# A change to a kernel

A Trainium2 kernel in raw Bass. Each change is traced through the code before it is run; then its result is given, and at the end why.

## The inputs

From the reference program:

~~~python
kernel_name = 'mk_prb_d1_jaxref_r4_4aa810'
~~~

The reference program's inputs, by name, type and shape:

~~~text
L0_attn_hidden_states: float32 [4, 1024, 512]
L0_attn_Wq: float32 [512, 2048]
L0_attn_bq: float32 [2048]
L0_attn_Wcmp: float32 [512, 1]
L0_attn_bcmp: float32 [1]
L0_attn_Wk: float32 [512, 128]
L0_attn_bk: float32 [128]
L0_attn_Wv: float32 [512, 128]
L0_attn_bv: float32 [128]
L0_attn_Wlk: float32 [512, 2048]
L0_attn_blk: float32 [2048]
L0_attn_Wlv: float32 [512, 2048]
L0_attn_blv: float32 [2048]
L0_attn_qn_w: float32 [128]
L0_attn_kn_w: float32 [128]
L0_attn_Wo: float32 [2048, 512]
L0_attn_bo: float32 [512]
L0_ffn_input2: float32 [512, 512]
L0_ffn_scale: float32 []
L0_ffn_scale1: float32 []
~~~

## The kernel

This version passes the check below. Parts that the changes do not touch are left out, as marked.

~~~python
from contextlib import ExitStack
import concourse.bass as bass
from concourse import mybir
F32 = mybir.dt.float32
F32R = mybir.dt.float32r
BF16 = mybir.dt.bfloat16
F8 = mybir.dt.float8e4
ALU = mybir.AluOpType
ACT = mybir.ActivationFunctionType
NB, SEQ, HID, NH, D = 4, 1024, 512, 16, 128
NT = SEQ // 128
KT = HID // 128
NG = NH // 2
NU = NB * NG * NT
NTT = NB * NT
NEG = -1e30
GONE = -3e38
BIG = 3.4e38
RMS_EPS = 128 * 1e-6
SQD = float(D) ** 0.5
# ... lines 21 to 33 stand in the diff
).split()
def units_of(u):
    return [u] if u % 8 == 0 else [u, u - 1] if u % 2 == 0 else [u - 1, u]
def width(u):
    return 32 * (u % 8 + 1)
def nloc(u):
    return 128 if u % 8 == 0 else 256
def pblocks(u):
    return ([0] if u % 8 == 0 else [0, 1]) + ([2] if u % 8 < 4 else [2, 3])
def unit_at(s, lag):
# ... lines 44 to 64 stand in the diff
def ffn_at(s, lag):
    for t in range(NTT):
        if ffn_base(t) + lag == s:
            return t
    return None
def weight_chunks():
# ... lines 71 to 80 stand in the diff
for _q, (_kind, _, _c, _) in enumerate(CHUNKS):
    LANDED.append((LANDED[_q - 2] if _q >= 2 else 0) + (2 if _kind == "w" and _c < 4 else 1))
def w_index(gi, c):
    return gi * 6 + c
def o_index(gi, c):
    return gi * 2 + c
def build(nc, x, Wq, bq, Wcmp, bcmp, Wk, bk, Wv, bv, Wlk, blk, Wlv, blv, qnw, knw, Wo, bo,
          W2, sc0, sc1, consts, tabs, ctabs, out):
    ctx = ExitStack()
    def sb(name, shape, dt=F32):
        return ctx.enter_context(nc.sbuf_tensor(name, shape, dt))
    def ps(name, shape):
        return ctx.enter_context(nc.psum_tensor(name, shape, F32))
    with ctx:
        S = {name: ctx.enter_context(nc.semaphore("s_" + name)) for name in SIGNALS}
# ... lines 96 to 102 left out
        wl = sb("wl", [128, 2, KT, 768], F32R)
        woh = sb("woh", [128, 2, 512], F32R)
        wol = sb("wol", [128, 2, 512], F32R)
        acc = sb("acc", [128, NT, 512])
# ... lines 107 to 109 left out
        raw = sb("raw", [128, 2, 2, 2, 128])
        t1 = sb("t1", [128, 2, 2, 64])
        t2 = sb("t2", [128, 2, 2, 64])
        tA = sb("tA", [128, 2, NT, 64])
        tB = sb("tB", [128, 2, NT, 64])
        cA = sb("cA", [128, 2, 64])
# ... lines 116 to 123 stand in the diff
        ckh = sb("ckh", [128, 256], F32R)
        ckl = sb("ckl", [128, 256], F32R)
        cv = sb("cv", [128, 2, 2, 128])
        xt = sb("xt", [128, XR, 512])
        q8 = sb("q8", [128, QR, 512], BF16)
# ... lines 129 to 131 left out
        qb = sb("qb", [128, 512], BF16)
        qn = sb("qn", [128, 512], BF16)
        w2q = sb("w2q", [128, KT, 512], BF16)
        et = sb("et", [128, KT, 128])
        wkv = sb("wkv", [128, KT, 256])
        bkv = sb("bkv", [1, 256])
        ckr = sb("ckr", [128, 128])
        ct = sb("ct", [128, 2, 64])
        wcb = sb("wcb", [128, 512])
        bob = sb("bob", [128, 512])
# ... lines 142 to 148 stand in the diff
        dg = sb("dg", [128, 128])
        eg = sb("eg", [128, 2, 128])
        wm = sb("wm", [128, 32])
        sm = sb("sm", [128, 16])
# ... lines 153 to 155 left out
        ss = sb("ss", [128, 4, 4])
        r4 = sb("r4", [128, 4, 4])
        ngr = sb("ngr", [128, 4, 2])
        mm = sb("mm", [128, 4, 2, 9])
        nm = sb("nm", [128, 4, 2, 2])
        su = sb("su", [128, 4, 2, 2])
        rs = sb("rs", [128, 4, 2, 2])
# ... lines 163 to 169 left out
        bVC = ps("bVC", [128, 512])
        bT = ps("bT", [128, 512])
        bS2 = ctx.enter_context(nc.psum_tensor("bS", [128, 2, 512], F32))
        bS = [bS2[:, 0], bS2[:, 1]]
        bP = [ps("bP0", [128, 512]), ps("bP1", [128, 512])]
        bY = ps("bY", [128, 512])
        ident = cst[:, C_ID:C_ID + 128]
        def flat(ap):
            return ap.rearrange("p a b c -> p (a b c)")
        def pair(ap):
            return ap.rearrange("p a b -> p (a b)")
        def f32(ap):
            return ap.bitcast(F32)
# ... lines 183 to 207 left out
        def run_sync(e):
# ... lines 209 to 272 left out
            def store(u):
                b, i = u // 64, u % 8
                if b == 0:
                    e.wait_ge(S["bo0"], i + 1)
                else:
                    e.wait_ge(S["acc"], u + 1)
                e.dma_start(out[b, i * 128:(i + 1) * 128, :], acc[:, i, :]).then_inc(S["d_o%d" % i], 16)
# ... lines 280 to 308 left out
            load_acc(7)
            e.dma_start(bob[:, :], bc(bo, 512)).then_inc(S["d_3"], 16)
            e.dma_start(blT[:, :], blv.rearrange("(h d) -> d h", d=128),
# ... lines 312 to 324 stand in the diff
                if u2 is not None and (u2 // 8) % 8 == 7 and u2 + 8 < NU:
                    fetch_x(u2 // 64 * 8 + 8 + u2 % 8)
                while qnext < len(CHUNKS) and CHUNKS[qnext][3] <= s + 1:
                    load_chunk(qnext)
                    qnext += 1
                if s % 8 == 6 and 0 < s // 8 + 1 < NU // 8:
# ... lines 331 to 333 left out
                t = ffn_at(s, 5)
                if t is not None and t >= 8:
                    park_ini(t)
# ... lines 337 to 342 stand in the diff
            free = {"T": None, "Y": None, "V": None}
            def x_there(u):
                if u < 8:
                    e.wait_ge(S["lo_x"], u + 1)
                elif u // 8 % NG == 0:
                    e.wait_ge(S["d_r%d" % (u % 8)], 32 * (u // 64))
            def proj_qk(u, half):
                gi, i, w = u // 8, u % 8, u // 8 % 2
# ... lines 351 to 356 left out
                for kt in (0, 1) if half == 0 else (2, 3):
# ... lines 358 to 361 left out
                    last = e.matmul(bQK[:, :], al, b, start=False, stop=kt == 3)
                if half == 1:
                    last.then_inc(S["qk"], 1)
            def proj_v(u):
                gi, i, w = u // 8, u % 8, u // 8 % 2
# ... lines 367 to 371 left out
                for kt in range(KT):
# ... lines 373 to 376 left out
                    last = e.matmul(bVC[:, 0:256], al, b, start=False, stop=kt == KT - 1)
                last.then_inc(S["v"], 1)
            def tr(u):
# ... lines 380 to 382 left out
                for k in range(4):
                    last = e.transpose(bT[:, k * 128:(k + 1) * 128], raw[:, u % 2, k // 2, k % 2, :], ident)
                last.then_inc(S["tr"], 1)
                free["T"] = ("lo_qk", u + 1)
            def scores(u, h):
                b, i, C = u // 64, u % 8, width(u)
                if h == 0:
                    e.wait_ge(S["lo_qk"], u + 1)
                    if u == 0:
# ... lines 392 to 399 stand in the diff
                q_, ql_ = qkh[:, h, 0, :], qkl[:, h, 0, :]
                kh = qkh[:, h, 1:5, :].rearrange("p a c -> p (a c)")[:, 0:n]
                kl = qkl[:, h, 1:5, :].rearrange("p a c -> p (a c)")[:, 0:n]
                e.matmul(bS[h][:, 0:n], q_, kh, start=True, stop=False)
                e.matmul(bS[h][:, 0:n], q_, kl, start=False, stop=False)
                e.matmul(bS[h][:, 0:n], ql_, kh, start=False, stop=True).then_inc(S["s"], 1)
            def turn_p(u, h):
                a = 2 * u + h
                e.wait_ge(S["norm"], a + 1)
                if a >= 2:
                    e.wait_ge(S["p"], a - 1)
                for n, k in enumerate(pblocks(u)):
                    last = e.transpose(bP[h][:, n * 128:(n + 1) * 128], P[:, u % 2, h, k * 128:(k + 1) * 128], ident)
                last.then_inc(S["pt"], 1)
            def values(u, h):
                b, i = u // 64, u % 8
                ts_ = units_of(u)
                if h == 0:
                    e.wait_ge(S["p"], 2 * u + 2)
                    e.wait_ge(S["put_v"], min(u + 3, NU))
                    if i % 4 == 0:
                        e.wait_ge(S["css"], 2 * b + i // 4 + 1)
                    for n in range(i // 4 + 1):
                        c = slice((len(ts_) + n) * 128, (len(ts_) + n + 1) * 128)
                        e.matmul(bVC[:, 256:512], cv[:, b % 2, n, :], pt[:, :, c], start=n == 0, stop=False)
                dst = bVC[:, 256 + h * 128:384 + h * 128]
                for n, t in enumerate(ts_):
                    last = e.matmul(dst, v_[:, t % 4, h, :], pt[:, h, n * 128:(n + 1) * 128],
                                    start=False, stop=n == len(ts_) - 1 and h == 1)
                last.then_inc(S["c"], 1)
                free["V"] = u + 1
            def out_proj(u, h):
                if h == 0:
                    e.wait_ge(S["lo_c"], u + 1)
                    e.wait_ge(S[free["Y"][0]], free["Y"][1])
                    if u % 8 == 0:
                        e.wait_ge(S["wolo"], o_index(u // 8, 1) + 1)
                a, al = ch[:, u % 2, h, :], cl[:, u % 2, h, :]
                e.matmul(bY[:, :], a, woh[:, h, :], start=h == 0, stop=False)
                e.matmul(bY[:, :], a, wol[:, h, :], start=False, stop=False)
                last = e.matmul(bY[:, :], al, woh[:, h, :], start=False, stop=h == 1)
                if h == 1:
                    last.then_inc(S["wo"], 1)
                    free["Y"] = ("acc", u + 1)
            def turn_x(t):
# ... lines 445 to 447 left out
                for kt in range(KT):
                    last = e.transpose(bT[:, kt * 128:(kt + 1) * 128], xt[:, t % XR, kt * 128:(kt + 1) * 128], ident)
# ... lines 450 to 478 left out
            def ffn(t):
                e.wait_ge(S["q8"], 4 + ffn_pos(t) + 1)
                e.wait_ge(S[free["Y"][0]], free["Y"][1])
                for kt in range(KT):
                    last = e.matmul(bY[:, :], q8[:, ffn_pos(t) % QR, kt * 128:(kt + 1) * 128], w2q[:, kt, :],
# ... lines 484 to 486 left out
            def blv_out(g):
                e.wait_ge(S["wolo"], o_index(g, 1) + 1)
# ... lines 489 to 491 left out
                for h in range(2):
                    a, al = (w[:, 2 * g + h:2 * g + h + 1].broadcast_to([128, 128]) for w in (blh, bll))
                    e.matmul(bY[:, :], a, woh[:, h, :], start=h == 0, stop=False)
                    e.matmul(bY[:, :], a, wol[:, h, :], start=False, stop=False)
                    last = e.matmul(bY[:, :], al, woh[:, h, :], start=False, stop=h == 1)
                last.then_inc(S["bw"], 1)
# ... lines 498 to 511 stand in the diff
                    scores(u2, 1)
                if ffn_at(s, 3) is not None:
                    ffn(ffn_at(s, 3))
                if u4 is not None:
                    values(u4, 0)
                    values(u4, 1)
                if u0 is not None:
# ... lines 519 to 530 stand in the diff
                    entries(tile_at(s, "et"))
                if tile_at(s, "turn") is not None:
                    turn_x(tile_at(s, "turn"))
        def run_scalar(e):
# ... lines 535 to 540 left out
            def put_p(u, h):
                n = len(pblocks(u)) * 128
                e.wait_ge(S["pt"], 2 * u + h + 1)
                if u >= 1:
                    e.wait_ge(S["c"], 2 * (u - 1) + h + 1)
                e.activation(pt[:, h, 0:n], bP[h][:, 0:n], ACT.Copy).then_inc(S["p"], 1)
# ... lines 547 to 560 stand in the diff
                last.then_inc(S["kscale"], 1)
            def exp_l(u, h):
                pl = P[:, u % 2, h, 0:nloc(u)]
# ... lines 564 to 577 stand in the diff
                    e.wait_ge(S["c"], 2 * (u - 3) + 2)
                e.activation(pair(v_[:, u % 4]), bVC[:, 0:256], ACT.Copy).then_inc(S["put_v"], 1)
            def hi_c(u):
# ... lines 581 to 583 left out
                e.activation(pair(ch[:, u % 2]), bVC[:, 256:512], ACT.Copy).then_inc(S["hi_c"], 1)
            def hi_wo(q):
                gi, c = CHUNKS[q][1:3]
                e.wait_ge(S["d_w%d" % (q % 2)], 16 * LANDED[q])
                if gi >= 1:
                    e.wait_ge(S["wo"], 8 * gi)
                e.activation(woh[:, c, :], wr[:, q % 2, :], ACT.Copy).then_inc(S["wohi"], 1)
            def hi_x(t):
# ... lines 592 to 594 left out
                dst = xh[:, t] if t < 8 else xsh[:, :, :]
# ... lines 596 to 614 left out
            def put_et(t):
                e.wait_ge(S["et"], t + 1)
                if t >= 4:
                    e.wait_ge(S["kv"], t // 4)
                e.activation(et[:, :, (t % 4) * 32:(t % 4 + 1) * 32], bY[:, 0:128].rearrange("p (k c) -> p k c", k=KT),
                             ACT.Copy).then_inc(S["put_et"], 1)
            def put_kv(k):
                b = k // 2
                e.wait_ge(S["kv"], k + 1)
                if k >= 1:
                    e.wait_ge(S["ct"], k)
                    e.wait_ge(S["css"], k)
                e.activation(ckr[:, :], bY[:, 0:128], ACT.Copy)
# ... lines 628 to 639 stand in the diff
                    src = bT[:, 0:128].unsqueeze(1).broadcast_to([128, 2, 128])
                else:
                    dst, src = ckh[:, c], bT[:, 0:128]
                e.activation(dst, src, ACT.Copy).then_inc(S["hi_ck"], 1)
            e.wait_ge(S["isc"], 1)
            for s in range(FIRST, LAST):
# ... lines 646 to 679 stand in the diff
                    hi_ck(block_at(s, "hi"))
                if block_at(s, "put") is not None:
                    put_kv(block_at(s, "put"))
                if 1 <= s <= KT:
                    cast_w2(s - 1)
        def run_vector(e):
            def put_qk(u):
# ... lines 687 to 691 left out
                e.tensor_tensor(flat(raw[:, u % 2]), bQK[:, :], flat(br[:, u // 8 % 2]), ALU.add).then_inc(S["raw"], 1)
            def rope_a(u):
                e.wait_ge(S["raw"], u + 1)
                if u >= 1:
                    e.wait_ge(S["add"], u)
                else:
# ... lines 698 to 712 stand in the diff
                e.wait_ge(S["t2"], u + 1)
                e.tensor_tensor(raw[:, u % 2, :, :, 0:64], t1[:, :, :, :], t2[:, :, :, :],
                                ALU.add).then_inc(S["add"], 1)
            def lo_qk(u):
                e.wait_ge(S["hi_qk"], u + 1)
                e.tensor_tensor(qk_of(qkl, u), bT[:, :].rearrange("p (h k c) -> p h k c", h=2, k=2),
                                f32(qk_of(qkh, u)), ALU.subtract).then_inc(S["lo_qk"], 1)
            def neg_r(u):
                e.wait_ge(S["r4"], u + 1)
                e.tensor_scalar(ngr[:, u % 4], r4[:, u % 4, 0:4:2], -1.0, None, ALU.mult,
                                ALU.bypass).then_inc(S["ngr"], 1)
            def mask_cmp(u):
                d_ = bS2[:, :, 256 + width(u) - 32:256 + width(u)]
# ... lines 726 to 737 left out
            def neg_max(u):
                m = mm[:, u % 4, :, 0:9:8]
                e.wait_ge(S["m8"], 2 * u + 2)
                e.wait_ge(S["ttr"], 2 * u + 2)
                if u % 8 == 0:
                    e.wait_ge(S["ngr"], u // 8 + 1)
                    by, first, r = NEG / 10, ALU.max, ngr[:, u % 4]
                else:
                    e.wait_ge(S["r4"], u + 1)
                    by, first, r = -1.0, ALU.mult, r4[:, u % 4, 0:4:2]
                e.scalar_tensor_tensor(out=nm[:, u % 4], in0=m, scalar=by, in1=r.unsqueeze(2).broadcast_to([128, 2, 2]),
# ... lines 749 to 770 stand in the diff
                e.reciprocal(rs[:, u % 4], (su if u % 8 else rs)[:, u % 4]).then_inc(S["rs"], 1)
            def lo_c(u):
                e.wait_ge(S["hi_c"], u + 1)
                e.tensor_tensor(pair(cl[:, u % 2]), bVC[:, 256:512], f32(pair(ch[:, u % 2])),
                                ALU.subtract).then_inc(S["lo_c"], 1)
            def add_out(u):
                a = acc[:, u % 8, :]
                e.wait_ge(S["wo"], u + 1)
                if (u // 8) % 8 != 0:
                    e.wait_ge(S["acc"], u - 7)
                elif u < 64:
# ... lines 782 to 788 stand in the diff
                gi, c = CHUNKS[q][1:3]
                e.wait_ge(S["wohi"], o_index(gi, c) + 1)
                e.tensor_tensor(wol[:, c, :], wr[:, q % 2, :], f32(woh[:, c, :]), ALU.subtract).then_inc(S["wolo"], 1)
            def norm_stats(t):
                rows_loaded(e, t)
                if t >= 2:
                    e.wait_ge(S["xn"], t - 1)
                e.bn_stats(st[:, t % 2, 0:6], rows(t)).then_inc(S["bs"], 1)
                e.wait_ge(S["bs"], t + 1)
                e.bn_aggr(st[:, t % 2, 6:8], st[:, t % 2, 0:6]).then_inc(S["ba"], 1)
                e.wait_ge(S["ba"], t + 1)
                e.tensor_scalar(st[:, t % 2, 8:9], st[:, t % 2, 7:8], 1e-5, None, ALU.add, ALU.bypass).then_inc(S["xv"], 1)
            def normalise(t):
                xs = xt[:, t % XR, :]
                e.wait_ge(S["rstd"], t + 1)
                if t >= XR:
                    e.wait_ge(S["et"], t - XR + 1)
                e.tensor_scalar(xs, rows(t), st[:, t % 2, 6:7], st[:, t % 2, 9:10], ALU.subtract, ALU.mult).then_inc(S["xn"], 1)
                e.wait_ge(S["xn"], t + 1)
                e.tensor_tensor_reduce(junkd[:, :], xs, wcb[:, :], 1.0, 0.0, ALU.mult, ALU.add,
                                       smt[:, t % 2, 0:1]).then_inc(S["wl"], 1)
                e.wait_ge(S["wl"], t + 1)
                if t >= 2:
                    e.wait_ge(S["ew"], t - 1)
                e.tensor_scalar(smt[:, t % 2, 2:3], smt[:, t % 2, 0:1], bcm[:, 0:1], None, ALU.add, ALU.bypass).then_inc(S["wlb"], 1)
                e.wait_ge(S["wlb"], t + 1)
                if t >= 1:
                    e.wait_ge(S["bc"], t)
                e.tensor_scalar(dg[:, :], ident, smt[:, t % 2, 2:3], None, ALU.mult, ALU.bypass).then_inc(S["dg"], 1)
            def lo_x(t):
                hi, lo = (xh[:, t], xl[:, t]) if t < 8 else (xsh[:, :, :], xsl[:, :, :])
                e.wait_ge(S["b8"], t + 1)
                if t >= 9:
                    e.wait_ge(S["d_xs"], 32 * (t - 8))
                e.tensor_tensor(pair(lo), bT[:, :], f32(pair(hi)), ALU.subtract).then_inc(S["lo_x"], 1)
# ... lines 824 to 842 left out
                e.tensor_scalar(qb[:, :], b, 120.0, -120.0, ALU.min, ALU.max).then_inc(S["qb"], 1)
                e.wait_ge(S["qb"], n + 1)
                e.tensor_tensor(qb[:, :], b, qb[:, :], ALU.subtract).then_inc(S["qd"], 1)
            def rejoin(n):
                dst = w2q[:, n, :] if n < KT else q8[:, (n - KT) % QR, :]
# ... lines 848 to 852 left out
            def weights4(t):
# ... lines 854 to 856 left out
                e.tensor_tensor(smt[:, t % 2, 11:12], smt[:, t % 2, 10:11], smt[:, t % 2, 5:6], ALU.mult).then_inc(S["wtok"], 1)
                e.wait_ge(S["wtok"], t + 1)
                if t >= 1:
                    e.wait_ge(S["et"], t)
                e.tensor_scalar(wm[:, :], cst[:, C_SEL:C_SEL + 32], smt[:, t % 2, 11:12], None, ALU.mult,
                                ALU.bypass).then_inc(S["wm"], 1)
            def init(t, s):
                a = rows(t)
# ... lines 865 to 871 stand in the diff
                                       op1=ALU.add).then_inc(S["init"], 1)
            def rope_ck(k):
                e.wait_ge(S["css"], k + 1)
                e.tensor_scalar(sm[:, 13:14], sm[:, 12:13], RMS_EPS, None, ALU.add, ALU.bypass).then_inc(S["cke"], 1)
                if k == 0:
                    e.wait_ge(S["tab"], 1)
                e.tensor_tensor(ct[:, 0, :], ckr[:, 0:64], cA[:, k % 2, :], ALU.mult)
                e.tensor_tensor(ct[:, 1, 0:32], ckr[:, 32:64], cB[:, k % 2, 0:32], ALU.mult)
                e.tensor_tensor(ct[:, 1, 32:64], ckr[:, 0:32], cB[:, k % 2, 32:64], ALU.mult).then_inc(S["cm"], 1)
# ... lines 881 to 888 left out
            def lo_ck(k):
                e.wait_ge(S["hi_ck"], k + 1)
                if k < 2:
                    lo, hi = qkl[:, :, 3 + k, :], qkh[:, :, 3 + k, :]
                    src = bT[:, 0:128].unsqueeze(1).broadcast_to([128, 2, 128])
                else:
                    c = slice((k % 2) * 128, (k % 2 + 1) * 128)
                    lo, hi, src = ckl[:, c], ckh[:, c], bT[:, 0:128]
                e.tensor_tensor(lo, src, f32(hi), ALU.subtract).then_inc(S["lo_ck"], 1)
            def tables():
                b8_ = [128, NT, 64]
                e.wait_ge(S["d_t"], 16 * 10)
                for j in range(2):
# ... lines 902 to 906 left out
                    for k in range(2):
                        d_, s_ = slice(32 * k, 32 * k + 32), slice(32 - 32 * k, 64 - 32 * k)
# ... lines 909 to 912 left out
                for k in range(2):
                    d_, s_ = slice(32 * k, 32 * k + 32), slice(32 - 32 * k, 64 - 32 * k)
                    e.tensor_tensor(cB[:, :, d_], cB[:, :, d_], w[:, s_].unsqueeze(1).broadcast_to([128, 2, 32]),
                                    ALU.mult)
                e.tensor_tensor(wqk[:, :], wrow[:, 64:128], wrow[:, 192:256], ALU.mult).then_inc(S["tab"], 1)
            def bias_row(g):
                e.wait_ge(S["bw"], g + 1)
                if g:
                    e.wait_ge(S["bo2"], g)
                e.tensor_tensor(bob[:, :], bob[:, :], bY[:, :], ALU.add).then_inc(S["bo2"], 1)
            e.wait_ge(S["d_c"], 16 * 5)
            e.tensor_scalar(isc[:, 2:4], isc[:, 0:2], 0.5, None, ALU.mult, ALU.bypass)
            e.reciprocal(sm[:, 14:16], isc[:, 0:2]).then_inc(S["rsc"], 1)
# ... lines 926 to 976 stand in the diff
                    if c[0] == "o" and c[3] == s:
# ... lines 978 to 987 stand in the diff
                    rejoin(KT + ffn_pos(ffn_at(s, 1)))
                if 2 <= s < 2 + KT:
                    excess(s - 2)
                    rejoin(s - 2)
                if s == 2 - AHEAD:
                    tables()
                if s == 0:
                    e.wait_ge(S["d_3"], 32)
                    e.tensor_scalar(blT[:, :], blT[:, :], 0.5, None, ALU.mult, ALU.bypass).then_inc(S["blh"], 1)
# ... lines 997 to 999 left out
                    e.tensor_tensor(bll[:, :], blT[:, :], f32(blh[:, :]), ALU.subtract).then_inc(S["bl"], 1)
        def run_gpsimd(e):
            def power_qk(u):
# ... lines 1003 to 1008 stand in the diff
                e.wait_ge(S["xv"], t + 1)
                e.tensor_tensor(st[:, t % 2, 9:10], st[:, t % 2, 8:9], mh[:, 0:1], ALU.pow).then_inc(S["rstd"], 1)
# ... lines 1011 to 1016 stand in the diff
                    if u >= 2:
                        e.wait_ge(S["pt"], 2 * (u - 2) + 2)
                    e.memset(P[:, u % 2, :, 256 + C:256 + top_], 0.0)
# ... lines 1020 to 1025 stand in the diff
                e.wait_ge(S["raw"], u + 1)
                if u >= 1:
                    e.wait_ge(S["add"], u)
                else:
                    e.wait_ge(S["tab"], 1)
                for k in range(2):
                    d_, s_ = slice(32 * k, 32 * k + 32), slice(32 - 32 * k, 64 - 32 * k)
                    last = e.tensor_tensor(t2[:, :, :, d_], raw[:, u % 2, :, :, s_],
                                           tB[:, :, u % 8, d_].unsqueeze(1).broadcast_to([128, 2, 2, 32]), ALU.mult)
                last.then_inc(S["t2"], 1)
            def split(q):
                _, gi, c, _ = CHUNKS[q]
                h_, l_, src = w_parts(q)
                e.wait_ge(S["d_w%d" % (q % 2)], 16 * LANDED[q])
                if gi >= 2:
                    e.wait_ge(S["qk"], 8 * (gi - 1))
                    e.wait_ge(S["v"], 8 * (gi - 1))
                e.tensor_scalar(h_, src, 1.0, 1.0, ALU.mult, ALU.mult).then_inc(S["sh"], 1)
                e.wait_ge(S["sh"], w_index(gi, c) + 1)
                e.tensor_tensor(l_, src, f32(h_), ALU.subtract).then_inc(S["split"], 1)
            def add_bo(t):
                a = acc[:, t % 8, :]
                if t < 8:
                    e.wait_ge(S["acc"], 56 + t + 1)
                    e.wait_ge(S["bo2"], NG)
                else:
                    e.wait_ge(S["d_a%d" % (t % 8)], 16 * (t // 8 + 1))
                e.tensor_tensor(a, a, bob[:, :], ALU.add).then_inc(S["bo0" if t < 8 else "bo"], 1)
            def quant_nan(n):
                dst = w2q[:, n, :] if n < KT else q8[:, (n - KT) % QR, :]
                e.wait_ge(S["qs"], n + 1)
                if n:
                    e.wait_ge(S["q8"], n)
# ... lines 1059 to 1070 stand in the diff
            e.memset(onef[:, :], 1.0)
            e.memset(mh[:, :], -0.5).then_inc(S["ones"], 1)
# ... lines 1073 to 1102 stand in the diff
            run_sync(e)
        @block.tensor
        def _(e):
            run_tensor(e)
# ... lines 1107 to 1131 left out
        both = np.stack([np.concatenate([co, co], 1), np.concatenate([-si, si], 1)])
# ... lines 1133 to 1136 left out
def kernel(**inputs):
# ... lines 1138 to 1146 left out
    for name, v in given.items():
# ... lines 1148 to 1150 left out
        args.append(nc.dram_tensor("in_" + name, a.shape, mybir.dt.from_np(a.dtype), kind="ExternalInput").ap())
# ... lines 1152 to 1155 left out
~~~

## The check

Each version is built for the chip and then run in the instruction-level simulator with its race detector on. The run must end, and the outputs must be finite and agree with the reference within bounds. A version can fail by a data race, a semaphore race, a deadlock, NaN or inf, wrong values, a read of memory that it has not written, or a refusal by the build. The simulator fills memory that was never written with NaN and refuses most reads of bytes that still belong to an earlier tile.

## Change 1, to the kernel above

~~~diff
--- before.py
+++ after.py
@@ -21,13 +21,13 @@
 XR, QR = 2, 2
 C_ID, C_MK, C_MG, C_SEL, C_M32, C_N = 0, 128, 512, 640, 672, 704
 AHEAD = 6
-FIRST, LAST = -AHEAD, NU + 5
+FIRST, LAST = -AHEAD, NU + 6
 SIGNALS = (
     "tr qk v s pt c wo xt bc et kv ct ff bw "
     "kscale hi_qk p sq el es put_v hi_c wohi hi_x b8 ew put_et css hi_ck c8 "
-    "lo_qk stt rs raw t1 krest veps add ngr mc m8 ttr mr nm lo_c acc wolo bs ba xv xn wl wlb dg lo_x "
+    "lo_qk rs raw t1 krest veps add ngr mc m8 ttr mr nm lo_c acc wolo bs ba xv xn wl wlb dg lo_x "
     "eg neg re wtok wm init cke cm crest cadd cks lo_ck blh bl bo2 rsc isc wk tab rs0 "
-    "r4 rstd ckp norm t2 sh split bo bo0 ones newck old qb qd qs qn q8 "
+    "r4 rstd ckp norm t2 sh split bo bo0 ones newck old e8 s8 sub sqs qb qd qs qn q8 "
     "d_c d_3 d_t d_w0 d_w1 d_b0 d_b1 d_xs d_i0 d_i1 d_is "
     "d_r0 d_r1 d_r2 d_r3 d_r4 d_r5 d_r6 d_r7 "
     "d_a0 d_a1 d_a2 d_a3 d_a4 d_a5 d_a6 d_a7 d_o0 d_o1 d_o2 d_o3 d_o4 d_o5 d_o6 d_o7"
@@ -44,21 +44,21 @@
     return s - lag if 0 <= s - lag < NU else None
 def tile_base(t):
     return t - AHEAD if t < 8 else 64 * (t // 8 - 1) + 5 + 7 * (t % 8)
-LAGS = {"stats": 0, "power": 0, "norm": 1, "turn": 1, "hi": 1, "max": 2, "ew": 2, "lo": 2, "wm": 3, "et": 3,
-        "park": 3}
-BLOCK_LAGS = {"kv": 4, "put": 3, "rope": 4, "turn": 5, "hi": 4, "lo": 5}
+LAGS = {"stats": (0, 0), "power": (0, 0), "norm": (1, 1), "turn": (1, 2), "hi": (1, 2), "max": (2, 3), "ew": (2, 3),
+        "lo": (2, 3), "wm": (3, 4), "et": (3, 4), "park": (3, 4)}
+BLOCK_LAGS = {"kv": (4, 5), "put": (3, 4), "rope": (4, 5), "turn": (5, 6), "hi": (4, 5), "lo": (5, 6)}
 def tile_at(s, stage):
     for t in range(NTT):
-        if tile_base(t) + LAGS[stage] == s:
+        if tile_base(t) + LAGS[stage][t >= 8] == s:
             return t
     return None
 def block_at(s, stage):
     for k in range(NTT // 4):
-        if tile_base(4 * k + 3) + BLOCK_LAGS[stage] == s:
+        if tile_base(4 * k + 3) + BLOCK_LAGS[stage][k >= 2] == s:
             return k
     return None
 def ffn_base(t):
-    return 10 + 7 * t if t < 8 else tile_base(t) + 2
+    return 11 + 7 * t if t < 8 else tile_base(t) + 3
 FFN_ORDER = sorted(range(NTT), key=ffn_base)
 def ffn_pos(t):
     return FFN_ORDER.index(t)
@@ -71,10 +71,10 @@
     out = [("w", 0, c, c // 2 - AHEAD) for c in range(6)]
     for s in range(NU):
         gi, i = s // 8, s % 8
-        if i == 3:
+        if i == 4:
             out += [("o", gi, 0, s), ("o", gi, 1, s)]
-        if i != 3 and i != 7 and gi + 1 < NU // 8:
-            out.append(("w", gi + 1, i if i < 3 else i - 1, s))
+        if i != 4 and i != 7 and gi + 1 < NU // 8:
+            out.append(("w", gi + 1, i if i < 4 else i - 1, s))
     return out
 CHUNKS = weight_chunks()
 LANDED = []
@@ -116,8 +116,10 @@
         cB = sb("cB", [128, 2, 64])
         wqk = sb("wqk", [128, 64])
         P = sb("P", [128, 2, 2, 512])
-        es = sb("es", [128, 2, 256])
+        es = sb("es", [128, 2, 2, 256])
         rp = sb("rp", [128, 2, 256])
+        e8 = sb("e8", [128, 2, 2, 8])
+        sq = sb("sq", [128, 4, 128])
         pt = sb("pt", [128, 2, 512])
         ch = sb("ch", [128, 2, 2, 128], F32R)
         cl = sb("cl", [128, 2, 2, 128], F32R)
@@ -142,7 +144,7 @@
         br = sb("br", [128, 2, 2, 2, 128])
         cst = sb("cst", [128, C_N])
         onef = sb("onef", [128, 128])
-        junk = sb("junk", [128, 5, 128], BF16)
+        junk = sb("junk", [128, 128], BF16)
         xs = nc.dram_tensor("xs", (NTT, 2, 128, 512), F32, kind="Internal").ap()
         inis = nc.dram_tensor("inis", (NTT, 128, 512), F32, kind="Internal").ap()
         junkd = sb("junkd", [128, 512], BF16)
@@ -312,13 +314,11 @@
                         allow_slow_non_contiguous=True).then_inc(S["d_3"], 16)
             qnext = 6
             for s in range(FIRST, LAST):
-                u6, u2 = unit_at(s, 4 if s >= NU else 6), unit_at(s, 2)
-                u8 = unit_at(s, 8)
+                u6, u2 = unit_at(s, 7), unit_at(s, 2)
+                u8 = unit_at(s, 9)
                 if tile_at(s, "park") is not None and tile_at(s, "park") >= 8:
                     park_x(tile_at(s, "park"))
-                if s >= NU and s < NU + 2:
-                    store(s - 6)
-                if u6 is not None and (u6 // 8) % 8 == 7:
+                if u6 is not None and (u6 // 8) % 8 == 7 and s < NU:
                     store(u6)
                 if u8 is not None and (u8 // 8) % 8 == 7 and u8 + 8 < NU:
                     load_acc(u8 // 64 * 8 + 8 + u8 % 8)
@@ -337,6 +337,8 @@
                 t = tile_at(s + 1, "stats")
                 if t is not None and t >= 8:
                     load_ini(t)
+            for u in range(NU - 7, NU):
+                store(u)
             for i in range(NT):
                 e.wait_ge(S["d_o%d" % i], 16 * NB)
         def run_tensor(e):
@@ -392,8 +394,8 @@
                         e.wait_ge(S["old"], 1)
                     if b == 0 and i % 4 == 0:
                         e.wait_ge(S["lo_ck"], i // 4 + 1)
-                    if i == 0 and b:
-                        e.wait_ge(S["newck"], b)
+                    if i % 4 == 0 and b:
+                        e.wait_ge(S["newck"], 2 * b - 1 + i // 4)
                 if u >= 1:
                     e.wait_ge(S["es"], 2 * (u - 1) + h + 1)
                 n = 256 + C
@@ -498,14 +500,14 @@
                 free["Y"] = ("bo2", g + 1)
             e.wait_ge(S["d_c"], 16 * 5)
             for s in range(FIRST, LAST):
-                u0, u1, u2, u3, u4 = (unit_at(s, lag) for lag in range(5))
+                u0, u1, u2, u3, u4, u5 = (unit_at(s, lag) for lag in range(6))
                 if u0 is not None:
                     proj_qk(u0, 0)
                 if block_at(s, "kv") is not None:
                     ckv(block_at(s, "kv"))
                 if block_at(s, "turn") is not None:
                     turn_ck(block_at(s, "turn"))
-                if 0 <= s < 64 and s % 8 == 5:
+                if 0 <= s < 64 and s % 8 == 6:
                     blv_out(s // 8)
                 if u2 is not None:
                     scores(u2, 0)
@@ -519,12 +521,12 @@
                     proj_qk(u0, 1)
                 if u1 is not None:
                     tr(u1)
+                if u5 is not None:
+                    out_proj(u5, 0)
+                    out_proj(u5, 1)
                 if u3 is not None:
                     turn_p(u3, 0)
                     turn_p(u3, 1)
-                if u4 is not None:
-                    out_proj(u4, 0)
-                    out_proj(u4, 1)
                 if u1 is not None:
                     proj_v(u1)
                 if tile_at(s, "et") is not None:
@@ -547,14 +549,12 @@
             def squares(u):
                 e.wait_ge(S["raw"], u + 1)
                 if u >= 1:
-                    e.wait_ge(S["sq"], u)
-                for k in range(4):
-                    last = e.activation(junk[:, k, :], raw[:, u % 2, k // 2, k % 2, :], ACT.Square,
-                                        accum_out=ss[:, u % 4, k:k + 1])
-                last.then_inc(S["sq"], 1)
+                    e.wait_ge(S["sqs"], u)
+                e.activation(pair(sq[:, :, :]), flat(raw[:, u % 2]), ACT.Square).then_inc(S["sq"], 1)
             def kscale(u):
                 e.wait_ge(S["r4"], u + 1)
                 e.wait_ge(S["add"], u + 1)
+                e.wait_ge(S["krest"], u + 1)
                 for h in range(2):
                     k_ = raw[:, u % 2, h, 1, :]
                     last = e.activation(k_, k_, ACT.Copy, scale=r4[:, u % 4, 2 * h + 1:2 * h + 2])
@@ -564,14 +564,20 @@
                 e.wait_ge(S["nm"], u + 1)
                 e.activation(pl, pl, ACT.Exp, scale=r4[:, u % 4, 2 * h:2 * h + 1], bias=nm[:, u % 4, h, 1:2],
                              accum_out=su[:, u % 4, h, 1:2]).then_inc(S["el"], 1)
+            def exp_8(u, h):
+                e.wait_ge(S["nm"], u + 1)
+                if u >= 2:
+                    e.wait_ge(S["mr"], 2 * (u - 2) + 2)
+                    e.wait_ge(S["s8"], u - 1)
+                e.activation(e8[:, u % 2, h, :], mm[:, u % 4, h, 0:8], ACT.Exp, scale=r4[:, u % 4, 2 * h:2 * h + 1],
+                             bias=nm[:, u % 4, h, 0:1]).then_inc(S["e8"], 1)
             def exp_s(u, h):
                 C = width(u)
                 e.wait_ge(S["nm"], u + 1)
-                e.wait_ge(S["mr"], 2 * u + h + 1)
-                if u >= 1:
-                    e.wait_ge(S["stt"], 2 * (u - 1) + h + 1)
-                e.activation(es[:, h, 0:C], bS[h][:, 256:256 + C], ACT.Exp, scale=r4[:, u % 4, 2 * h:2 * h + 1],
-                             bias=nm[:, u % 4, h, 0:1]).then_inc(S["es"], 1)
+                if u >= 2:
+                    e.wait_ge(S["sub"], u - 1)
+                e.activation(es[:, u % 2, h, 0:C], bS[h][:, 256:256 + C], ACT.Exp,
+                             scale=r4[:, u % 4, 2 * h:2 * h + 1], bias=nm[:, u % 4, h, 0:1]).then_inc(S["es"], 1)
             def put_v(u):
                 e.wait_ge(S["v"], u + 1)
                 if u >= 3:
@@ -628,12 +634,12 @@
                 if b >= 2:
                     e.wait_ge(S["c"], 2 * (64 * (b - 1) - 1) + 1)
                 e.activation(cv[:, b % 2, k % 2, :], bY[:, 128:256], ACT.Copy)
-                e.activation(junk[:, 4, :], bY[:, 0:128], ACT.Square, accum_out=sm[:, 12:13]).then_inc(S["css"], 1)
+                e.activation(junk[:, :], bY[:, 0:128], ACT.Square, accum_out=sm[:, 12:13]).then_inc(S["css"], 1)
             def hi_ck(k):
                 b = k // 2
                 e.wait_ge(S["ct"], k + 1)
                 if b >= 2:
-                    e.wait_ge(S["newck"], b - 1)
+                    e.wait_ge(S["newck"], 2 * (b - 1))
                 c = slice((k % 2) * 128, (k % 2 + 1) * 128)
                 if b == 0:
                     dst = qkh[:, :, 3 + k % 2, :]
@@ -646,34 +652,34 @@
                 u0, u1, u2, u3, u4 = (unit_at(s, lag) for lag in range(5))
                 if u1 is not None:
                     kscale(u1)
-                if u2 is not None:
-                    exp_l(u2, 0)
                 if u4 is not None:
                     hi_c(u4)
                 if u2 is not None:
+                    exp_8(u2, 0)
+                    exp_8(u2, 1)
                     exp_s(u2, 0)
+                    exp_s(u2, 1)
                 if u1 is not None:
                     hi_qk(u1)
+                if u0 is not None:
+                    squares(u0)
                 if u3 is not None:
                     put_p(u3, 0)
                     put_p(u3, 1)
-                for q, c in enumerate(CHUNKS):
-                    if c[0] == "o" and c[3] == s:
-                        hi_wo(q)
-                if u2 is not None:
-                    exp_s(u2, 1)
-                if u0 is not None:
-                    squares(u0)
-                if u2 is not None:
-                    exp_l(u2, 1)
+                if u1 is not None:
+                    put_v(u1)
                 if tile_at(s, "hi") is not None:
                     hi_x(tile_at(s, "hi"))
                 if tile_at(s, "et") is not None:
                     put_et(tile_at(s, "et"))
                 if tile_at(s, "hi") is not None:
                     cast_x(tile_at(s, "hi"))
-                if u1 is not None:
-                    put_v(u1)
+                if u2 is not None:
+                    exp_l(u2, 0)
+                    exp_l(u2, 1)
+                for q, c in enumerate(CHUNKS):
+                    if c[0] == "o" and c[3] == s:
+                        hi_wo(q)
                 if tile_at(s, "ew") is not None:
                     exp_w(tile_at(s, "ew"))
                 if block_at(s, "hi") is not None:
@@ -698,15 +704,13 @@
                     e.wait_ge(S["tab"], 1)
                 e.tensor_tensor(t1[:, :, :, :], raw[:, u % 2, :, :, 0:64],
                                 tA[:, :, u % 8, :].unsqueeze(1).broadcast_to([128, 2, 2, 64]), ALU.mult).then_inc(S["t1"], 1)
-            def rope_rest(u):
-                kr = raw[:, u % 2, :, 1, 64:128]
+            def sum_qk(u):
                 e.wait_ge(S["sq"], u + 1)
-                if u == 0:
-                    e.wait_ge(S["tab"], 1)
-                e.tensor_tensor(kr, kr, wqk[:, :].unsqueeze(1).broadcast_to([128, 2, 64]),
-                                ALU.mult).then_inc(S["krest"], 1)
+                if u >= 4:
+                    e.wait_ge(S["r4"], u - 3)
+                e.tensor_reduce(ss[:, u % 4], sq[:, :, :], mybir.AxisListType.X, ALU.add).then_inc(S["sqs"], 1)
             def eps_qk(u):
-                e.wait_ge(S["sq"], u + 1)
+                e.wait_ge(S["sqs"], u + 1)
                 e.tensor_scalar(ss[:, u % 4], ss[:, u % 4], RMS_EPS, None, ALU.add, ALU.bypass).then_inc(S["veps"], 1)
             def rope_add(u):
                 e.wait_ge(S["t1"], u + 1)
@@ -749,22 +753,22 @@
                                        op0=first, op1=ALU.mult).then_inc(S["nm"], 1)
             def strike(u, h):
                 C, a = width(u), 2 * u + h
-                e.wait_ge(S["m8"], a + 1)
-                e.match_replace(rp[:, h, 0:C], mm[:, u % 4, h, 0:8], bS[h][:, 256:256 + C], GONE).then_inc(S["mr"], 1)
-            def pick(u, h):
-                C = width(u)
-                e.wait_ge(S["es"], 2 * u + h + 1)
-                if u >= 2:
-                    e.wait_ge(S["pt"], 2 * (u - 2) + h + 1)
-                e.scalar_tensor_tensor(out=P[:, u % 2, h, 256:256 + C], in0=rp[:, h, 0:C], scalar=GONE,
-                                       in1=es[:, h, 0:C], op0=ALU.is_equal, op1=ALU.mult,
-                                       accum_out=su[:, u % 4, h, 0:1]).then_inc(S["stt"], 1)
+                e.wait_ge(S["e8"], a + 1)
+                e.wait_ge(S["es"], a + 1)
+                if u >= 1:
+                    e.wait_ge(S["sub"], u)
+                e.match_replace(rp[:, h, 0:C], e8[:, u % 2, h, :], es[:, u % 2, h, 0:C], 0.0).then_inc(S["mr"], 1)
+            def sum_8(u):
+                e.wait_ge(S["e8"], 2 * u + 2)
+                if u >= 4:
+                    e.wait_ge(S["rs"], u - 3)
+                e.tensor_reduce(su[:, u % 4, :, 0], e8[:, u % 2], mybir.AxisListType.X, ALU.add).then_inc(S["s8"], 1)
             def sums(u):
-                e.wait_ge(S["stt"], 2 * u + 2)
+                e.wait_ge(S["s8"], u + 1)
                 e.wait_ge(S["el"], 2 * u + 2)
                 e.tensor_scalar(rs[:, u % 4], su[:, u % 4], 1e-9, None, ALU.max, ALU.bypass).then_inc(S["rs0"], 1)
             def inverse(u):
-                e.wait_ge(S["stt"], 2 * u + 2)
+                e.wait_ge(S["s8"], u + 1)
                 e.wait_ge(S["el"], 2 * u + 2)
                 if u % 8 == 0:
                     e.wait_ge(S["rs0"], u // 8 + 1)
@@ -782,7 +786,7 @@
                     e.wait_ge(S["xn"], u + 1)
                 else:
                     e.wait_ge(S["bo"], u // 64 * 8 + u % 8 - 7)
-                if u < 64 and u + 4 >= ffn_base(u % 8) + 3:
+                if u < 64 and u + 5 >= ffn_base(u % 8) + 3:
                     e.wait_ge(S["init"], ffn_pos(u % 8) + 1)
                 e.tensor_tensor(a, bY[:, :], a, ALU.add).then_inc(S["acc"], 1)
             def lo_wo(q):
@@ -865,7 +869,7 @@
                 e.wait_ge(S["ff"], ffn_pos(t) + 1)
                 e.wait_ge(S["xn"], t + 1)
                 if t < 8:
-                    done = [u for u in range(t, 64, 8) if u < s - 4]
+                    done = [u for u in range(t, 64, 8) if u < s - 5]
                     if done:
                         e.wait_ge(S["acc"], done[-1] + 1)
                 e.scalar_tensor_tensor(out=a, in0=bY[:, :], scalar=isc[:, 4:5], in1=a, op0=ALU.mult,
@@ -926,51 +930,53 @@
             e.wait_ge(S["rsc"], 1)
             e.tensor_tensor(isc[:, 4:5], sm[:, 14:15], sm[:, 15:16], ALU.mult).then_inc(S["isc"], 1)
             for s in range(FIRST, LAST):
-                u0, u1, u2, u3, u4 = (unit_at(s, lag) for lag in range(5))
+                u0, u1, u2, u3, u4, u5 = (unit_at(s, lag) for lag in range(6))
                 if tile_at(s, "max") is not None:
                     group_max(tile_at(s, "max"))
                 if u1 is not None:
+                    sum_qk(u1)
                     eps_qk(u1)
                     rope_a(u1)
-                if u3 is not None and u3 % 8 == 0:
-                    sums(u3)
-                if tile_at(s, "stats") is not None:
-                    norm_stats(tile_at(s, "stats"))
+                if tile_at(s, "lo") is not None:
+                    lo_x(tile_at(s, "lo"))
                 if u1 is not None:
                     rope_add(u1)
                 if u3 is not None:
+                    if u3 % 8 == 0:
+                        sums(u3)
                     inverse(u3)
-                if tile_at(s, "lo") is not None:
-                    lo_x(tile_at(s, "lo"))
+                if block_at(s, "lo") is not None:
+                    lo_ck(block_at(s, "lo"))
+                if 0 <= s < 64 and s % 8 == 6:
+                    bias_row(s // 8)
                 if tile_at(s, "wm") is not None:
                     weights4(tile_at(s, "wm"))
-                if block_at(s, "lo") is not None:
-                    lo_ck(block_at(s, "lo"))
-                if 0 <= s < 64 and s % 8 == 5:
-                    bias_row(s // 8)
                 if u2 is not None:
                     mask_max(u2, 0)
                     mask_cmp(u2)
                     max8(u2, 0)
-                    strike(u2, 0)
                     mask_max(u2, 1)
                     max8(u2, 1)
                     neg_max(u2)
-                if tile_at(s, "norm") is not None:
-                    normalise(tile_at(s, "norm"))
-                if ffn_at(s, 3) is not None:
-                    init(ffn_at(s, 3), s)
                 if u4 is not None:
                     lo_c(u4)
                 if u0 is not None:
                     put_qk(u0)
                 if u2 is not None:
-                    strike(u2, 1)
-                    pick(u2, 0)
+                    strike(u2, 0)
                 if u1 is not None:
                     lo_qk(u1)
-                if u4 is not None:
-                    add_out(u4)
+                if u2 is not None:
+                    strike(u2, 1)
+                    sum_8(u2)
+                if ffn_at(s, 3) is not None:
+                    init(ffn_at(s, 3), s)
+                if u5 is not None:
+                    add_out(u5)
+                if tile_at(s, "stats") is not None:
+                    norm_stats(tile_at(s, "stats"))
+                if tile_at(s, "norm") is not None:
+                    normalise(tile_at(s, "norm"))
                 if block_at(s, "rope") is not None:
                     rope_ck(block_at(s, "rope"))
                 for q, c in enumerate(CHUNKS):
@@ -978,10 +984,6 @@
                         lo_wo(q)
                 if u1 is not None and u1 % 8 == 0:
                     neg_r(u1)
-                if u2 is not None:
-                    pick(u2, 1)
-                if u0 is not None:
-                    rope_rest(u0)
                 if ffn_at(s, 0) is not None:
                     excess(KT + ffn_pos(ffn_at(s, 0)))
                 if ffn_at(s, 1) is not None:
@@ -1003,6 +1005,7 @@
                 e.wait_ge(S["veps"], u + 1)
                 if u >= 4:
                     e.wait_ge(S["es"], 2 * (u - 4) + 2)
+                    e.wait_ge(S["e8"], 2 * (u - 4) + 2)
                     e.wait_ge(S["el"], 2 * (u - 4) + 2)
                 e.tensor_tensor(r4[:, u % 4], ss[:, u % 4], mh[:, 0:4], ALU.pow).then_inc(S["r4"], 1)
             def power_x(t):
@@ -1011,6 +1014,18 @@
             def power_ck(k):
                 e.wait_ge(S["cke"], k + 1)
                 e.tensor_tensor(sm[:, 14:15], sm[:, 13:14], mh[:, 0:1], ALU.pow).then_inc(S["ckp"], 1)
+            def rope_rest(u):
+                kr = raw[:, u % 2, :, 1, 64:128]
+                e.wait_ge(S["sq"], u + 1)
+                e.tensor_tensor(kr, kr, wqk[:, :].unsqueeze(1).broadcast_to([128, 2, 64]),
+                                ALU.mult).then_inc(S["krest"], 1)
+            def keep_8(u):
+                C = width(u)
+                e.wait_ge(S["mr"], 2 * u + 2)
+                if u >= 2:
+                    e.wait_ge(S["pt"], 2 * (u - 2) + 2)
+                e.tensor_tensor(P[:, u % 2, :, 256:256 + C], es[:, u % 2, :, 0:C], rp[:, :, 0:C],
+                                ALU.subtract).then_inc(S["sub"], 1)
             def normalise_p(u, h):
                 C, top_ = width(u), 128 * (u % 8 // 4 + 1)
                 if h == 0 and C < top_:
@@ -1020,6 +1035,7 @@
                 pl, pc = P[:, u % 2, h, 0:nloc(u)], P[:, u % 2, h, 256:256 + C]
                 if h == 0:
                     e.wait_ge(S["rs"], u + 1)
+                    e.wait_ge(S["sub"], u + 1)
                 e.tensor_scalar(pl, pl, rs[:, u % 4, h, 1:2], 0.5, ALU.mult, ALU.mult)
                 e.tensor_scalar(pc, pc, rs[:, u % 4, h, 0:1], 0.5, ALU.mult, ALU.mult).then_inc(S["norm"], 1)
             def rope_b(u):
@@ -1059,12 +1075,12 @@
                 e.tensor_scalar(qn[:, :], dst, BIG / 450.0, 0.0, ALU.mult, ALU.mult).then_inc(S["qn"], 1)
                 e.wait_ge(S["qn"], n + 1)
                 e.tensor_tensor(dst, dst, qn[:, :], ALU.add).then_inc(S["q8"], 1)
-            def new_ck(b):
-                e.wait_ge(S["lo_ck"], 2 * b + 2)
+            def new_ck(b, n):
+                e.wait_ge(S["lo_ck"], 2 * b + n + 1)
                 e.wait_ge(S["s"], 2 * (64 * b - 1) + 2)
                 for dst, src in ((qkh, ckh), (qkl, ckl)):
-                    d_ = dst[:, :, 3:5, :].rearrange("p h a c -> p h (a c)")
-                    last = e.tensor_copy(d_, f32(src[:, :]).unsqueeze(1).broadcast_to([128, 2, 256]))
+                    s_ = f32(src[:, n * 128:(n + 1) * 128]).unsqueeze(1).broadcast_to([128, 2, 128])
+                    last = e.tensor_copy(dst[:, :, 3 + n, :], s_)
                 last.then_inc(S["newck"], 1)
             e.memset(f32(qkh[:, :, 2, :]), 0.0)
             e.memset(f32(qkl[:, :, 2, :]), 0.0).then_inc(S["old"], 1)
@@ -1073,30 +1089,39 @@
             e.wait_ge(S["ones"], 1)
             for s in range(FIRST, LAST):
                 u0, u2 = unit_at(s, 0), unit_at(s, 2)
-                if u2 is not None and u2 >= 64 and u2 % 64 == 0:
-                    new_ck(u2 // 64)
+                if u2 is not None and u2 % 64 == 63 and u2 + 1 < NU:
+                    new_ck(u2 // 64 + 1, 0)
                 if u0 is not None:
                     rope_b(u0)
+                    rope_rest(u0)
+                if u2 is not None and u2 % 64 == 63 and u2 + 1 < NU:
+                    new_ck(u2 // 64 + 1, 1)
                 if ffn_at(s, 2) is not None:
                     quant_nan(KT + ffn_pos(ffn_at(s, 2)))
                 if 3 <= s < 3 + KT:
                     quant_nan(s - 3)
                 if block_at(s, "rope") is not None:
                     power_ck(block_at(s, "rope"))
-                for q, c in enumerate(CHUNKS):
-                    if c[0] == "w" and c[3] == s:
-                        split(q)
                 if tile_at(s, "power") is not None:
                     power_x(tile_at(s, "power"))
+                if s < 0:
+                    for q, c in enumerate(CHUNKS):
+                        if c[0] == "w" and c[3] == s:
+                            split(q)
                 if u0 is not None:
                     power_qk(u0)
                 if u2 is not None:
+                    keep_8(u2)
                     normalise_p(u2, 0)
                     normalise_p(u2, 1)
-                if 61 <= s < 69:
-                    add_bo(s - 61)
-                if s >= 64 and s // 64 < NB and 2 <= s % 64 < 10:
-                    add_bo(s // 64 * 8 + s % 64 - 2)
+                if s >= 0:
+                    for q, c in enumerate(CHUNKS):
+                        if c[0] == "w" and c[3] == s:
+                            split(q)
+                if 62 <= s < 70:
+                    add_bo(s - 62)
+                if s >= 64 and s // 64 < NB and 3 <= s % 64 < 11:
+                    add_bo(s // 64 * 8 + s % 64 - 3)
         block = ctx.enter_context(nc.Block())
         @block.sync
         def _(e):
~~~

### Trace

1. Hunks in order.
- `LAST` is NU+6; signals lose `stt` and gain `e8 s8 sub sqs`.
- `LAGS`, `BLOCK_LAGS` and `ffn_base` shift, mostly for t>=8; "o" chunks move to i==4.
- `es` gets two slots, `e8` and `sq` are new, `junk` shrinks.
- Sync: store lag 7, acc reload lag 9, seven tail stores.
- Tensor: `newck` count, `blv_out` at 6, `out_proj` at lag 5 before `turn_p`.
- Scalar: `squares` writes `sq`, `exp_8` is new, `exp_s` drops `mr`, order changes.
- Vector: `sum_qk`, `sum_8`, and `strike` on `es`; `pick` goes.
- GpSimd: `rope_rest`, `keep_8`, `new_ck(b, n)`, later `split` and `add_bo`.

2. Lifetime of `sq` and `ss`. `squares(u)` waits `sqs >= u`, so `sum_qk(u-1)` has read `sq`. `sum_qk` waits `sq >= u+1`, and for u=4 `r4 >= 1`, so `power_qk(0)` has read `ss[0]`. `eps_qk` waits `sqs >= u+1`. The reduction takes [128,4,128] to [128,4]. Ordered.

3. `rope_rest` lost its `tab` wait. Who protects `wqk`? GpSimd issues `rope_b(0)` first, which waits `tab`. The update of k[64:128] waits `sq`, so Scalar has read the raw k. `kscale` gained `wait_ge(S["krest"], u + 1)`. The rope adds touch only columns 0:64. Closed.

4. `exp_s` no longer waits `mr`. Can Vector and Scalar meet in a `bS` bank? The Trainium skill's PSUM page makes even two reads of one bank and quadrant a collision. `strike` now reads `es`, not `bS`. The reads by `max8` and `mask_max` precede `nm`, since `neg_max` waits `m8 >= 2u+2` and `ttr >= 2u+2`; `exp_s` waits `nm`. The next scores wait `es`. No overlap.

5. Rings. Is `e8[u%2]` free for u=2? `exp_8` waits `mr >= 2` and `s8 >= 1`, which covers both readers of unit 0. `es[0]` for u=2 waits `sub >= 1`, so `keep_8(0)` is done. `rp` is single: `strike(u)` waits `sub >= u`. `keep_8` waits `mr >= 2u+2`, and `mr` implies `es`. Could `mm[u%4]` be overwritten by `max8(u+4)` while Scalar reads it? Vector has already passed `e8 >= 2u+2` in `strike(u, 1)`. `r4` reuse waits `es`, `e8` and `el`. Closed.

6. `P`: `keep_8` waits `pt >= 2(u-2)+2` before writing. `normalise_p` waits `sub >= u+1` and `rs >= u+1` before reading, even on the same engine. The memset covers 256+C to 256+top_, disjoint from `keep_8`. For u=0, C=32 and top_=128, every column of block 2 is filled.

7. Values: does matching exponentials select the same eight? `e8` and `es` use the same function, scale and bias on copies of the same fp32 scores, so their bits agree. A replaced element is 0, hence es-rp is the exponential, and 0 elsewhere. Masked entries: for u%8==0 a fully masked row has m=-1e30, bias 1e29·r and argument -9e29·r, giving 0; the denominator is clamped to 1e-9. An exponential tie keeps the weight sum and can only exchange nearly equal scores. `sum_8` takes [128,2,8] to a [128,2] strided output, and waits `rs >= u-3` for reuse. Finite and close.

8. Can the four queues stall? GpSimd `power_qk(s)` waits `veps` from Vector step s+1 and stands before `keep_8(s-2)`. Vector at step s needs only `sub >= s-2`, given by `keep_8(s-3)` one GpSimd step earlier. It passes, then reaches `sum_qk(s)`, whose `sq` comes from Scalar step s. `rope_add(s)` needs `t2`, issued before `power_qk`. `inverse(s-2)` then frees `normalise_p(s-2)`. No ring.

9. Tensor at step s: `out_proj(s-5)` precedes `turn_p(s-3)`. It needs `lo_c(s-5)` from the previous step and bY free, perhaps by this step's `init`. Vector `init` stands after `lo_qk(s-1)`, whose `hi_qk` needs `tr(s-1)`; that transpose is earlier on Tensor. Scalar reaches `hi_qk` before `put_p`. `entries` may wait for `add_out(s-5)`, which follows `wo`. Scalar `put_et` now precedes `exp_l`, but `inverse` needs `el` only one step later. No cycle.

10. Block lags. k=0: tile_base(3)=-3, so `ckv` is at 1, put at 0, turn at 2, `hi_ck` at 1, `lo_ck` at 2. Put is last in Scalar step 0, and `ckv` follows only `proj_qk(1,0)`, needing `raw(0)` from Vector step 0. k=2: tile 11 has base 26, `put_et` at 30 precedes put at 30, `ckv` is at 31 and turn at 32. `scores(4)` at step 6 needs `lo_ck(1)`, also step 6 with its `turn_ck` before scores. Holds.

11. `newck`: GpSimd step 65 waits `s >= 128`, the scores of unit 63, then writes slots 3 and 4, counts 1 and 2. `scores(64)` waits 2·1-1+0=1 and reads 32 columns of slot 3; unit 68 waits 2 before slot 4. `hi_ck` for b=2 waits 2. Batch 3 uses counts 5 and 6. Consistent.

12. Output weights. `hi_wo` at 8gi+4 waits `wo >= 8gi`; `out_proj(8gi-1)` is at that same Tensor step and does not need the new weights. `out_proj(8gi)` is one step later and waits `wolo`. The staging slot needs `split` from GpSimd step 8gi+3, now late in that step; its `power_qk` needs only the start of Vector step 8gi+4. No cycle.

13. Accumulator. `add_out(u)` is at u+5; `init` at base+3 precedes it on Vector and takes u < s-5, the complement of `u + 5 >= ffn_base + 3`. Bias row 7 is at 62, `add_bo(0)` at the end of 62, its store at 63, reload at 65, next bias at 67, next add at 69. Loop stores end at NU-8 and the tail issues NU-7 to NU-1. `add_out(NU-1)` is at NU+4, inside the loop.

14. Build. SBUF grows 2048+128+2048-1024=3200 bytes per partition; the total cannot be formed. The net three new semaphores leave the list below the 256 on the core, of which some are reserved. GpSimd's new operands are all SBUF. The waits inside `turn_x`, `put_qk` and the sync loads are left out.

15. The riskiest access is GpSimd's `keep_8` reading `es` and `rp` while Scalar and Vector refill them; `sub` in `exp_s` and `strike` closes it. No printed line gives a failure, so a pass is forecast, with residual doubt on space and hidden waits.

Verdict before the run: it passes the check (chance of passing: 77 in 100).

### Result

The version failed with a data race.

~~~text
PsumBankConflict: PSUM bank conflict (core 0): PE WRITE(bVC) and the earlier DVE READ(bVC) both use PSUM bank 1, partitions 0-31, and nothing orders them: the earlier instruction is DVE instruction #5983 and engine PE is only synchronized with DVE instructions through #5982.
Prior Instruction I-45720 : DVE TensorTensor wait:S[s_hi_c]>=254 out=[dt.float32r@cl_set+256:[[512, 128], [1, 256]]] in=[dt.float32@bVC_set+256:[[512, 128], [1, 256]], dt.float32@ch_set+256:[[512, 128], [1, 256]]] op=AluOpType.subtract  update:S[s_lo_c]++1
Current Instruction I-19513 :  PE Matmult wait:S[s_put_v]>=256 out=[dt.float32@bVC_set+256:[[512, 128], [1, 256]]] in=[dt.float32@pt_set+256:[[1024, 128], [512, 2], [1, 128]], dt.float32@cv_set+256:[[512, 128], [1, 128]]] start_tensor_calc=True stop_tensor_calc=False tile_size=(128, 128) tile_position=(0, 0) 
~~~

## Trying a fix

The Matmult waiting for `put_v` 256 opens `values(254, 0)` at Tensor step 258. Instruction #5983, waiting for `hi_c` 254, is `lo_c(253)`, which reads the same columns 256:512 of `bVC`. Before the change, `out_proj(253)` waited for `lo_c` 254 at step 257, before those values. The new lag 5 puts it at step 258, after them. Earlier units are likely covered by a `lo_c` wait in the left-out head of `proj_v`, but the last `proj_v` runs at step 256, and `put_v` stays at 256 by the `min`. So neither `values(254, 0)` nor `values(255, 0)` has an order after the previous unit's `lo_c`. The repair must supply that order for both. Waiting in `values` for `lo_c` to reach u does so at the overwrite and keeps the new place of `out_proj`.

~~~diff
--- before.py
+++ after.py
@@ -420,4 +420,6 @@
                     e.wait_ge(S["p"], 2 * u + 2)
                     e.wait_ge(S["put_v"], min(u + 3, NU))
+                    if u >= 1:
+                        e.wait_ge(S["lo_c"], u)
                     if i % 4 == 0:
                         e.wait_ge(S["css"], 2 * b + i // 4 + 1)
~~~

`lo_c` at u means that `lo_c(u-1)` has finished reading `bVC`, and through its own wait `hi_c(u-1)` has too, so both tail units are ordered. The producer stands at Vector step u+3 and needs values issued at Tensor step u+3, while the new wait stands at step u+4, so no cycle appears. No memory or semaphore is added. The remaining risk is a second race, in the tail or behind a left-out wait, that this report hid. Chance of passing: 85 in 100.

The patched version passed the check.

The pass confirms that a wait for `lo_c` to reach u closes the race; the patched version was not run on a chip. It cures the fault and gives up only the tail's overlap of `values` with the previous `lo_c`. The `proj_v` cover was a guess at left-out lines. In print, `scores(u+2)` waits for `lo_qk`, which Vector issues after `lo_c(u-1)`, so up to u=253 the new wait repeats an order already there.

## Why change 1 failed

The Trainium skill's PSUM page says that the chip neither arbitrates nor stalls two engines on one bank and quadrant; an overlap raises an error and corrupts reads. A chip is therefore exposed, though whether these two would overlap in time is not run. The `lo_c` wait in `out_proj`, one step ahead of the next `values`, protected the bank before the change. `lo_c` is incremented by the reading instruction itself.

The trace in hindsight. No step traced who may overwrite `bVC` columns 256:512. Step 9 took up the moved `out_proj` and noted that it "needs `lo_c(s-5)`", but asked only whether the queues stall, not what else that wait protected.

Step 4 made the bank check for `bS` only, and step 15 called `keep_8` the riskiest access. Step 13 ran the tail by hand for stores and `add_out`, not for Tensor.

The printed code shows it. At Tensor step 258, `unit_at(258, 2)` is None, so no `scores` supplies the indirect order. The last `out_proj` before the values was unit 252, which gives `lo_c >= 253`. The wait of `scores(255)` for `lo_qk >= 256` reaches Vector step 256, while `lo_c(253)` is in step 257. Step 15's statement that no printed line gives a failure was therefore false. The patched version waits for the missing count directly.

To carry over. When a block moves to a later pipeline lag, list the waits it carried and find what now orders each buffer they protected. Repeat this for the last trips, where the stage that supplies an indirect order no longer runs.
